# A change to a kernel

A Trainium2 kernel in raw Bass. Each change is traced through the code before it is run; then its result is given, and at the end why.

## The inputs

From the reference program:

~~~python
kernel_name = 'mk_gnn_ffn_d1_gnn_r64_2a4c4d'
~~~

The reference program's inputs, by name, type and shape:

~~~text
x: float32 [50000, 256]
src: int32 [25000]
dst: int32 [25000]
L0_gnn_W1: float32 [256, 256]
L0_gnn_b1: float32 [256]
L0_gnn_W2: float32 [256, 256]
L0_gnn_b2: float32 [256]
L0_gnn_W3: float32 [256, 256]
L0_gnn_b3: float32 [256]
L0_ffn_attention_mask: float32 [8, 1, 1, 64]
L0_ffn_wr: float32 [256, 1]
L0_ffn_br: float32 [1]
L0_ffn_w1: float32 [256, 1024]
L0_ffn_b1: float32 [1024]
L0_ffn_w2: float32 [1024, 256]
L0_ffn_b2: float32 [256]
~~~

## The kernel

This version passes the check below. Parts that the changes do not touch are left out, as marked.

~~~python
from contextlib import ExitStack
import concourse.bass as bass
from concourse import mybir
ALU = mybir.AluOpType
ACT = mybir.ActivationFunctionType
AX_X = mybir.AxisListType.X
F32 = mybir.dt.float32
F32R = mybir.dt.float32r
F16 = mybir.dt.float16
I32 = mybir.dt.int32
RMAX = bass.bass_isa.ReduceOp.max
P = 128
RING = 4
WARM = 12
EPS = 1e-5
FAR = 1 << 20
class At:
    def __init__(self, group, off):
        self.n = group * RING + off
        self.slot = off % RING
        self.two = off % 2
        self.round = group + off // RING
def steps(eng, count, stages, peel=0):
    stages = [s if len(s) == 3 else (*s, None) for s in stages]
    def one(group, off, static):
        for stage, lag, only in stages:
            if only is not None and (off - lag) % RING != only:
                continue
            if static and not 0 <= off - lag < count:
                continue
            stage(At(group, off - lag))
    for v in range(WARM):
        one(0, v, True)
    with eng.Fori(WARM // RING, count // RING - peel) as group:
        for off in range(RING):
            one(group, off, False)
    lags = max(lag for _, lag, _ in stages)
    for v in range(count - RING * peel, count + lags):
        one(0, v, True)
# ... lines 40 to 42 left out
def alone(eng, sem, value):
    if not isinstance(value, int):
        eng.wait_ge(sem, value)
        eng.sem_inc(PASSED[0], 1)
    elif value > 0:
        eng.wait_ge(sem, value)
PASSED = [None]
def gnn_ffn(nc, x, src, dst, W1, b1, W2, b2, W3, b3, wr, br, w1, fb1, w2, fb2, out):
    N, D = x.shape
# ... lines 52 to 54 left out
    ET = -(-E // P)
    NP = -(-N // (2 * P))
    EXT = NP * 2 * P
    ROWS = EXT + ET * P
    COLS = 2 * NP
    HC = COLS // 4
    LAST_P = (N - (NP - 1) * 2 * P) // 2
# ... lines 62 to 65 left out
    DW = D + 8
    PAD_DST = 70000
    assert D == 256 and ET == NP and ET % RING == 0 and TC % 2 == 0 and COLS <= 512 and PAD_DST > ROWS - ET * P
    with ExitStack() as ctx:
        def sb(name, shape, dt=F32):
            return ctx.enter_context(nc.sbuf_tensor(name, shape, dt))
# ... lines 72 to 101 left out
        eps_t = sb("eps_t", [P, 1])
# ... lines 103 to 111 left out
        emit_i = sb("emit_i", [P, ET], I32)
# ... lines 113 to 129 left out
        w_all = sb("w_all", [P, 3 * NP])
# ... lines 131 to 147 left out
        bias = ring("bias", [P, 3, 2 * D])
        wr_row = ring("wr_row", [P, D])
        br_col = ring("br_col", [P, 1])
# ... lines 151 to 173 left out
        mv3 = ring("mv3", [P, RING, 3, 2])
        veps3 = ring("veps3", [P, RING, 3])
# ... lines 176 to 178 left out
        nb = ring("nb", [P, RING, 3, DW])
        x2n = ring("x2n", [P, RING, 3, D])
        dot3 = ring("dot3", [P, RING, 3])
# ... lines 182 to 228 left out
        with phase() as block:
            @block.sync
            def _(sp):
# ... lines 232 to 243 left out
                with sp.If(unsorted > 0):
                    with sp.Fori(0, E // CHUNK) as b:
# ... lines 246 to 249 left out
            def _(pool):
# ... lines 251 to 256 left out
                with pool.If(unsorted > 0):
# ... lines 258 to 260 left out
                    with pool.Fori(0, EC) as c:
                        g.tensor_copy(put_at[0:EP, :], rank_i[0:EP, bass.ds(c, 1)])
                        g.tensor_copy(put_src[0:EP, :], e_src[0:EP, bass.ds(c, 1)])
                        g.tensor_copy(put_dst[0:EP, :], e_dst[0:EP, bass.ds(c, 1)]).then_inc(u_pos, 1)
# ... lines 265 to 275 left out
            def _(dve):
# ... lines 277 to 295 left out
                with dve.If(unsorted > 0):
# ... lines 297 to 300 left out
                    with dve.Fori(0, E // CHUNK) as b:
# ... lines 302 to 304 left out
                        with dve.Fori(0, EC) as c:
                            step = (b * EC + c) * 4 + count[0]
                            v_.tensor_scalar(less[0:EP, :], other_f[0:EP, :], e_dst_f[0:EP, bass.ds(c, 1)], 0.0, ALU.is_lt,
                                             ALU.add, accum_out=n_less[0:EP, 0:1])
                            v_.tensor_scalar(before_it[0:EP, :], other_nf[0:EP, :], e_number[0:EP, bass.ds(c, 1)], None,
                                             ALU.is_lt).then_inc(u_step, 1)
                            alone(dve, u_step, step + 1)
                            v_.scalar_tensor_tensor(out=less[0:EP, :], in0=other_f[0:EP, :],
                                                    scalar=e_dst_f[0:EP, bass.ds(c, 1)], in1=before_it[0:EP, :],
# ... lines 314 to 316 left out
                            v_.tensor_tensor(n_less[0:EP, :], n_less[0:EP, :], n_same[0:EP, :], ALU.add).then_inc(u_step, 1)
                            alone(dve, u_step, step + 3)
                            v_.tensor_tensor(rank_f[0:EP, bass.ds(c, 1)], rank_f[0:EP, bass.ds(c, 1)], n_less[0:EP, :],
                                             ALU.add).then_inc(u_step, 1)
                            alone(dve, u_step, step + 4)
                        v_.tensor_scalar(other_nf[:, :], other_nf[:, :], float(CHUNK), None, ALU.add).then_inc(o_used, 1)
# ... lines 323 to 325 left out
        with phase() as block:
# ... lines 327 to 338 left out
            x_last = x[(NP - 1) * 2 * P:N, :].rearrange("(p s) d -> p (s d)", s=2)
            x_full = x[0:(NP - 1) * 2 * P, :]
            @block.sync
            def _(sp):
# ... lines 343 to 356 left out
                def load_x(v):
                    at_least(sp, p0_norm, v.n - RING + 1)
                    if isinstance(v.n, int) and v.n == NP - 1:
# ... lines 360 to 380 left out
                steps(sp, NP, [(load_dst_rows, 0, 0), (load_x_later, 0)], peel=1)
            @block.gpsimd
            def _(pool):
# ... lines 384 to 398 left out
                g.iota(node_i[:, :], pattern=[[2 * P, NP], [1, 2]], base=1, channel_multiplier=2).then_inc(s_const, 1)
                g.iota(ext_id[:, :], pattern=[[P, ET]], base=EXT, channel_multiplier=1).then_inc(s_const, 1)
                g.memset(eps_t[:, :], EPS).then_inc(s_const, 1)
                g.iota(lin_id[:, :], pattern=[[1, COLS]], base=0, channel_multiplier=COLS).then_inc(s_lin, 1)
                pool.wait_ge(s_inv_st, 16)
                def ask(v):
                    at_least(pool, da_kept, v.n - RING + 1)
                    g.tensor_copy(idx_a[:, v.slot:v.slot + 1], table_i[:, bass.ds(v.n, 1)]).then_inc(da_idx, 1)
# ... lines 407 to 410 left out
                def keep(v):
                    pool.wait_ge(da_got[v.slot], 16 * (v.round + 1))
                    g.tensor_copy(inv_dst[:, bass.ds(v.n, 1)], got_a[:, v.slot:v.slot + 1]).then_inc(da_kept, 1)
# ... lines 414 to 416 left out
                steps(pool, ET, [(root_of, 0), (keep, 3), (ask, 0)])
            @block.scalar
            def _(act):
                act.wait_ge(s_root, 1)
                nc.scalar.activation(inv[:, :], root[:, :], ACT.Sqrt).then_inc(s_root, 1)
                def add_eps(v):
                    act.wait_ge(p0_mv, v.n + 1)
                    nc.scalar.activation(veps[:, v.slot, :], mv[:, v.slot, :, 1], ACT.Identity,
                                         bias=eps_t[:, 0:1]).then_inc(p0_sd, 1)
# ... lines 426 to 432 left out
                steps(act, NP, [(add_eps, 0), (store_same, 1, 1), (store, 2)])
                for s in range(RING):
                    act.wait_ge(p0_st[s], 16 * NP // RING)
                act.wait_ge(so_st, 16 * NP // RING)
            @block.vector
            def _(dve):
# ... lines 439 to 451 left out
                link(v_.scalar_tensor_tensor(out=nat_f[:, 2, :, :], in0=nat_f[:, 2, :, :], scalar=float(FAR),
                                             in1=nat_f[:, 1, :, :], op0=ALU.mult, op1=ALU.add))
# ... lines 454 to 465 left out
                v_.tensor_copy(emit_i[:, :], turned[:, 2, :])
# ... lines 467 to 477 left out
                for k, ids in enumerate((src_i, dst_safe, emit_i, ext_id)):
                    v_.tensor_copy(tile_ids[:, :, k], ids[:, :])
                link(v_.scalar_tensor_tensor(out=table_f[:, :], in0=hi_f[:, :], scalar=float(P), in1=lo_f[:, :],
                                             op0=ALU.mult, op1=ALU.add))
# ... lines 482 to 484 left out
                def hots(v):
                    at_least(dve, s_count, v.n - RING + 1)
                    v_.tensor_scalar(hot_lo[:, v.slot, :], iota_p16[:, :], lo_f[:, bass.ds(v.n, 1)], None, ALU.is_equal)
                    v_.tensor_scalar(hot_hi[:, v.slot, :], iota_c16[:, :], hi_f[:, bass.ds(v.n, 1)], None,
                                     ALU.is_equal).then_inc(s_hot, 1)
                steps(dve, ET, [(hots, 0)])
                dve.wait_ge(s_count, ET)
                v_.tensor_scalar(root[:, :], pW[:, 0:COLS], 1.0, None, ALU.add).then_inc(s_root, 1)
# ... lines 493 to 496 left out
                link(v_.tensor_scalar(half[:, :], half[:, :], -0.5, 1.5, ALU.mult, ALU.add))
# ... lines 498 to 501 left out
                def statistics(v):
# ... lines 503 to 510 left out
                def normalise(v):
                    dve.wait_ge(p0_rs, v.n + 1)
                    v_.tensor_tensor(rstd[:, v.slot, :], rs[:, v.slot, :], inv[:, bass.ds(v.n * 2, 2)],
# ... lines 514 to 520 left out
                def same(v):
                    dve.wait_ge(dr_ld, 16 * (v.round + 1))
                    at_least(dve, so_st, 16 * v.round)
                    v_.tensor_tensor(same_out[:, :, :], dst_row[:, :].rearrange("p (r e) -> p r e", r=RING),
                                     turned[:, 1, bass.ds(v.n, RING)].rearrange("p (r o) -> p r o", o=1).to_broadcast([P, RING, P]),
                                     ALU.is_equal).then_inc(so_done, 1)
                steps(dve, NP, [(statistics, 0), (normalise, 1), (same, 0, 0)])
            @block.tensor
            def _(pe):
# ... lines 530 to 549 left out
                steps(pe, ET, [(tally, 0)])
# ... lines 551 to 563 left out
        (x2_done, x2e_done, xe_b, st_done, mv_done, ve_done, r_pow, r_done, n_done, d_done, w_done, nb_zero, last_step) = (sem(k) for k in (
            "x2_done", "x2e_done", "xe_b", "st_done", "mv_done", "ve_done", "r_pow", "r_done", "n_done", "d_done",
            "w_done", "nb_zero", "last_step"))
        X_LD, X_ST, N_ST, XE_LD, NE_ST, OE_ST = (sems("xr_ld"), sems("out_st"), sems("nb_st"), sems("xe_ld"),
                                                 sems("nbe_st"), sems("oute_st"))
        def total(layer, v):
            return v.n + layer * NP
        def rounds(layer, v):
            return v.round + layer * (NP // RING)
        def turn_pair(pe, layer):
            def stage(v):
# ... lines 575 to 577 left out
                for s in range(2):
                    for k in range(KC):
                        o = (s * KC + k) * P
                        last = nc.tensor.transpose(pT[v.two][:, o:o + P], xin[:, v.slot, o:o + P], ident[:, :])
                last.then_inc(t_done, 1)
            return stage
        def three_passes(out_ps, hi, lo, whi, wlo, add=False):
            for k in range(KC):
                nc.tensor.matmul(out_ps, hi(k), whi(k), start=(k == 0 and not add), stop=False, skip_group_check=add)
                nc.tensor.matmul(out_ps, hi(k), wlo(k), start=False, stop=False, skip_group_check=add)
                last = nc.tensor.matmul(out_ps, lo(k), whi(k), start=False, stop=(k == KC - 1), skip_group_check=add)
            return last
        def multiply_pair(pe, layer):
            def stage(v):
# ... lines 592 to 595 left out
                else:
                    if isinstance(v.n, int) and v.n < 2:
                        pe.wait_ge(z_done, 2 * NP)
                    at_least(pe, x2_done, v.n - 1)
                    pe.wait_ge(X_LD[v.slot], 16 * (v.round + 1))
                    nc.tensor.matmul(pO[v.two][:, :], ident[:, :], xres[:, v.slot, :], start=True, stop=False,
                                     skip_group_check=True)
                    nc.tensor.matmul(pO[v.two][:, :], one_r[0:2, :], bias_mix[0:2, :], start=False, stop=False,
                                     skip_group_check=True)
                for s in range(2):
                    last = three_passes(pO[v.two][:, s * D:(s + 1) * D],
                                        lambda k: xt_hi[:, v.two, s, k, :], lambda k: xt_lo[:, v.two, s, k, :],
# ... lines 608 to 619 left out
        def turn_tile(pe, layer):
            def stage(v):
# ... lines 622 to 624 left out
                for k in range(KC):
                    last = nc.tensor.transpose(pE[:, k * P:(k + 1) * P], tot[:, v.two, k * P:(k + 1) * P], ident[:, :])
                last.then_inc(et_done, 1)
            return stage
        def multiply_tile(pe, layer):
            def stage(v):
# ... lines 631 to 633 left out
                three_passes(pZ[:, 0:D], lambda k: et_hi[:, v.two, k, :], lambda k: et_lo[:, v.two, k, :],
                             lambda k: w_hi[:, layer, k, :], lambda k: w_lo[:, layer, k, :]).then_inc(pz_done, 1)
            return stage
        def high_pair(act, layer):
            def stage(v):
                n = total(layer, v)
                act.wait_ge(t_done, n + 1)
                at_least(act, o_done, n - 1)
                nc.scalar.activation(xt_hi[:, v.two, :, :, :].rearrange("p s k c -> p (s k c)"), pT[v.two][:, :],
                                     ACT.Copy).then_inc(xh_done, 1)
            return stage
        def low_pair(dve, layer):
            def stage(v):
                n = total(layer, v)
                dve.wait_ge(xh_done, n + 1)
                nc.vector.tensor_tensor(xt_lo[:, v.two, :, :, :].rearrange("p s k c -> p (s k c)"), pT[v.two][:, :],
                                        xt_hi[:, v.two, :, :, :].rearrange("p s k c -> p (s k c)").bitcast(F32),
                                        ALU.subtract).then_inc(xl_done, 1)
            return stage
        def high_tile(act, layer):
            def stage(v):
                n = total(layer, v)
                act.wait_ge(et_done, n + 1)
                at_least(act, pz_done, n - 1)
                nc.scalar.activation(et_hi[:, v.two, :, :].rearrange("p k c -> p (k c)"), pE[:, 0:D],
                                     ACT.Copy).then_inc(eh_done, 1)
            return stage
        def low_tile(dve, layer):
            def stage(v):
                n = total(layer, v)
                dve.wait_ge(eh_done, n + 1)
                nc.vector.tensor_tensor(et_lo[:, v.two, :, :].rearrange("p k c -> p (k c)"), pE[:, 0:D],
                                        et_hi[:, v.two, :, :].rearrange("p k c -> p (k c)").bitcast(F32),
                                        ALU.subtract).then_inc(el_done, 1)
            return stage
        def carry(dve, layer):
            def stage(v):
                n = total(layer, v)
                dve.wait_ge(M_LD[v.slot], 16 * (rounds(layer, v) + 1))
                if isinstance(v.n, int) and v.n == 0:
                    nc.vector.engine_nop().then_inc(carry_done, 1)
                    return
                dve.wait_ge(sum_done, n)
                nc.vector.scalar_tensor_tensor(out=msg[:, v.slot, :], in0=pS[:, 0:D],
                                               scalar=turned[:, 3, bass.ds(v.n, 1)], in1=msg[:, v.slot, :],
                                               op0=ALU.mult, op1=ALU.add).then_inc(carry_done, 1)
            return stage
        def add_own(dve, layer):
            def stage(v):
                n = total(layer, v)
                if layer == 0:
                    dve.wait_ge(OG_LD[v.slot], 16 * (v.round + 1))
                else:
                    dve.wait_ge(O_LD[v.slot], 16 * (rounds(layer - 1, v) + 1))
                dve.wait_ge(sum_done, n + 1)
                at_least(dve, et_done, n - 1)
                nc.vector.tensor_tensor(tot[:, v.two, :], pS[:, 0:D], own[:, v.slot, :], ALU.add).then_inc(tot_done, 1)
            return stage
        def fetch_first(pool):
            def stage(v):
# ... lines 694 to 697 left out
                g.tensor_copy(ids_now[:, v.slot, :], ids_flat[:, bass.ds(v.n * 4, 4)]).then_inc(i_m, 1)
# ... lines 699 to 709 left out
        def ask_row(pool):
            def stage(v):
# ... lines 712 to 714 left out
                g.tensor_copy(idx_r[:, v.slot:v.slot + 1], src_i[:, bass.ds(v.n, 1)]).then_inc(i_r, 1)
# ... lines 716 to 720 left out
        def fetch_second(pool):
            def stage(v):
                g = nc.gpsimd
                pool.wait_ge(R_LD[v.slot], 16 * (v.round + 1))
                g.tensor_copy(src_row[:, bass.ds(v.n, 1)], got_r[:, v.slot:v.slot + 1]).then_inc(r_kept, 1)
# ... lines 726 to 745 left out
        def stored(eng, layer):
            for s in range(RING):
                if layer == 0:
                    eng.wait_ge(p0_st[s], 16 * NP // RING)
                else:
                    eng.wait_ge(G_ST[s], 16 * layer * NP // RING)
# ... lines 752 to 754 left out
        with phase() as block:
            @block.sync
            def _(sp):
# ... lines 758 to 760 left out
                for l, b in enumerate((b1, b2, b3)):
                    for s in range(2):
                        sp.dma_start(bias[:, l, s * D:(s + 1) * D],
                                     b.rearrange("(o n) -> o n", o=1).to_broadcast([P, D])).then_inc(b_got, 16)
                sp.dma_start(wr_row[:, :], wr.rearrange("n o -> o n").to_broadcast([P, D])).then_inc(b_got, 16)
                sp.dma_start(br_col[:, :], br.rearrange("(o n) -> o n", o=1).to_broadcast([P, 1])).then_inc(b_got, 16)
# ... lines 767 to 771 left out
                for layer in range(2):
                    stored(sp, layer)
                    own_stage = [(load_own(sp, layer), 0)] if layer else []
                    steps(sp, NP, [(load_pair(sp, layer), 0), (load_same(sp, layer), 0), *own_stage,
                                   (store_tile(layer), 6)])
            @block.gpsimd
            def _(pool):
                stored(pool, 0)
                steps(pool, ET, [(fetch_first(pool), 0)])
# ... lines 781 to 783 left out
                steps(pool, ET, [(fetch_second(pool), 2), (ask_row(pool), 0)])
            @block.tensor
            def _(pe):
                for layer in range(2):
                    steps(pe, NP, [(turn_pair(pe, layer), 0), (multiply_pair(pe, layer), 1), (sum_tile(pe, layer), 0),
                                   (turn_tile(pe, layer), 1), (multiply_tile(pe, layer), 2)])
            @block.scalar
            def _(act):
                nc.scalar.preload_act_table(ACT.Gelu_apprx_tanh)
                def gelu_pair(layer):
                    def stage(v):
# ... lines 795 to 797 left out
                        nc.scalar.activation(gout[:, v.slot, :], zb[:, v.two, :], ACT.Gelu_apprx_tanh).then_inc(h_done, 1)
# ... lines 799 to 804 left out
                def gelu_tile(layer):
                    def stage(v):
# ... lines 807 to 809 left out
                        nc.scalar.activation(eh[:, v.two, :], ez[:, v.two, :], ACT.Gelu_apprx_tanh).then_inc(eg_done, 1)
                    return stage
                for layer in range(2):
                    steps(act, NP, [(high_pair(act, layer), 0), (gelu_tile(layer), 4), (gelu_pair(layer), 3),
                                    (store_pair(layer), 4), (high_tile(act, layer), 1)])
                for s in range(RING):
                    act.wait_ge(G_ST[s], 16 * 2 * NP // RING)
                    act.wait_ge(E_ST[s], 16 * 2 * ET // RING)
            @block.vector
            def _(dve):
# ... lines 820 to 827 left out
                def bias_pair(layer):
                    def stage(v):
                        n = total(layer, v)
                        dve.wait_ge(o_done, n + 1)
                        at_least(dve, h_done, n - 1)
                        v_.tensor_tensor(zb[:, v.two, :], pO[v.two][:, :], bias[:, layer, :], ALU.add).then_inc(z_done, 1)
                    return stage
                def bias_tile(layer):
                    def stage(v):
                        n = total(layer, v)
                        dve.wait_ge(pz_done, n + 1)
                        at_least(dve, eg_done, n - 1)
                        v_.scalar_tensor_tensor(out=ez[:, v.two, :], in0=pZ[:, 0:D], scalar=inv_dst[:, bass.ds(v.n, 1)],
                                                in1=bias[:, layer, 0:D], op0=ALU.mult, op1=ALU.add).then_inc(ez_done, 1)
                    return stage
                def scale_tile(layer):
                    def stage(v):
                        n = total(layer, v)
                        dve.wait_ge(eg_done, n + 1)
                        at_least(dve, E_ST[v.slot], 16 * rounds(layer, v))
                        v_.tensor_scalar(eo[:, v.slot, :], eh[:, v.two, :], inv_dst[:, bass.ds(v.n, 1)], None,
# ... lines 849 to 856 stand in the diff
        normed3 = normed[EXT:ROWS, :].rearrange("(t p) d -> t p d", p=P)
        ext_out3 = ext_out.rearrange("(t p) d -> t p d", p=P)
        L = 2
        def is_last(v):
            return isinstance(v.n, int) and v.n == NP - 1
        with phase() as block:
            @block.sync
            def _(sp):
                stored(sp, L)
                def load_x_pair(v):
                    at_least(sp, o_done, total(L, v) - RING + 1)
                    if is_last(v):
                        sp.dma_start(xres[0:LAST_P, v.slot, :], x_last).then_inc(X_LD[v.slot], 16)
                    else:
                        sp.dma_start(xres[:, v.slot, :], pair_rows(x_full, v.n)).then_inc(X_LD[v.slot], 16)
                def store_normed(v):
                    sp.wait_ge(w_done, v.n + 1)
                    sp.dma_start(pair_rows(normed[0:EXT, :], v.n), nb[:, v.slot, 0:2, :].rearrange("p s d -> p (s d)")
                                  ).then_inc(N_ST[v.slot], 16)
                def store_out(v):
                    sp.wait_ge(n_done, v.n + 1)
                    pair = x2n[:, v.slot, 0:2, :].rearrange("p s d -> p (s d)")
                    if is_last(v):
                        sp.dma_start(out_last, pair[0:LAST_P, :]).then_inc(X_ST[v.slot], 16)
                    else:
                        sp.dma_start(pair_rows(out_full, v.n), pair).then_inc(X_ST[v.slot], 16)
                def store_normed_tile(v):
                    sp.wait_ge(w_done, v.n + 1)
                    sp.dma_start(normed3[v.n], nb[:, v.slot, 2, :]).then_inc(NE_ST[v.slot], 16)
                def store_out_tile(v):
                    sp.wait_ge(n_done, v.n + 1)
                    sp.dma_start(ext_out3[v.n], x2n[:, v.slot, 2, :]).then_inc(OE_ST[v.slot], 16)
                steps(sp, NP, [(load_pair(sp, L), 0), (load_same(sp, L), 0), (load_own(sp, L), 0), (load_x_pair, 0),
# ... lines 890 to 895 stand in the diff
            def _(pool):
                g = nc.gpsimd
                stored(pool, L)
                def fetch_third(v):
                    alone(pool, sum_done, 2 * ET + v.n - RING + 1)
                    g.tensor_copy(idx_m[:, v.slot:v.slot + 1], src_row[:, bass.ds(v.n, 1)]).then_inc(i_m, 1)
                    alone(pool, i_m, ET + v.n + 1)
                    g.indirect_dma_start(out=msg[:, v.slot, :], out_offset=None, in_=rows[2],
                                         in_offset=bass.IndirectOffsetOnAxis(ap=idx_m[:, v.slot:v.slot + 1], axis=0)
                                         ).then_inc(M_LD[v.slot], 16)
                def fetch_residual(v):
                    alone(pool, x2e_done, v.n - RING + 1)
                    g.tensor_copy(idx_s[:, v.slot:v.slot + 1], dst_safe[:, bass.ds(v.n, 1)]).then_inc(i_s, 1)
# ... lines 909 to 912 left out
                def root_of(v):
                    pool.wait_ge(ve_done, v.n + 1)
                    g.tensor_tensor(rs3[:, v.slot, :], veps3[:, v.slot, :], half[:, 0:3], ALU.pow).then_inc(r_pow, 1)
                    pool.wait_ge(r_pow, 2 * v.n + 1)
                    g.tensor_tensor(shift3[:, v.slot, :], mv3[:, v.slot, :, 0], rs3[:, v.slot, :], ALU.mult).then_inc(r_pow, 1)
                    g.tensor_scalar(one_rs3[:, v.slot, :], rs3[:, v.slot, :], 1.0, None, ALU.add)
                    alone(pool, r_pow, 2 * v.n + 2)
                    g.tensor_scalar(shift3[:, v.slot, :], shift3[:, v.slot, :], -1.0, None, ALU.mult).then_inc(r_done, 1)
                def add_bias(v):
                    pool.wait_ge(XE_LD[v.slot], 16 * (v.round + 1))
                    g.tensor_tensor(xe[:, v.slot, :], xe[:, v.slot, :], bias[:, L, 0:D], ALU.add).then_inc(xe_b, 1)
                steps(pool, ET, [(fetch_third, 0), (fetch_residual, 2), (root_of, 6), (add_bias, 3)])
            @block.tensor
            def _(pe):
                pe.wait_ge(nb_zero, 1)
                steps(pe, NP, [(turn_pair(pe, L), 0), (multiply_pair(pe, L), 1), (sum_tile(pe, L), 0),
                               (turn_tile(pe, L), 1), (multiply_tile(pe, L), 2)])
            @block.scalar
            def _(act):
                def keep_pair(v):
                    act.wait_ge(o_done, total(L, v) + 1)
# ... lines 934 to 943 stand in the diff
                    at_least(act, NE_ST[v.slot], 16 * v.round)
                    for s in range(3):
                        last = nc.scalar.activation(nb[:, v.slot, s, 0:D], x2[:, v.slot, s, :], ACT.Identity,
                                                    bias=shift3[:, v.slot, s:s + 1], scale=rs3[:, v.slot, s:s + 1])
                    at_least(act, X_ST[v.slot], 16 * v.round)
                    at_least(act, OE_ST[v.slot], 16 * v.round)
                    for s in range(3):
# ... lines 951 to 967 stand in the diff
                v_.memset(nb[:, :, :, :], 0.0)
                v_.tensor_copy(one_r[:, :], ones[:, :])
                v_.tensor_copy(bias_hi[:, :], bias[:, L, :]).then_inc(last_step, 1)
                dve.wait_ge(last_step, 1)
                v_.tensor_tensor(bias_mix[:, :], bias[:, L, :], bias_hi[:, :].bitcast(F32), ALU.subtract).then_inc(last_step, 1)
                dve.wait_ge(last_step, 2)
                v_.tensor_copy(bias_mix[0:1, :], bias_hi[0:1, :]).then_inc(nb_zero, 1)
                dve.wait_ge(nb_zero, 1)
                def residual_tile(v):
                    dve.wait_ge(xe_b, v.n + 1)
                    at_least(dve, n_done, v.n - RING + 1)
                    dve.wait_ge(pz_done, total(L, v) + 1)
                    v_.scalar_tensor_tensor(out=x2[:, v.slot, 2, :], in0=pZ[:, 0:D], scalar=inv_dst[:, bass.ds(v.n, 1)],
                                            in1=xe[:, v.slot, :], op0=ALU.mult, op1=ALU.add).then_inc(x2e_done, 1)
                def statistics(v):
# ... lines 983 to 985 left out
                        last = v_.bn_stats(stats3[:, v.slot, s, :], x2[:, v.slot, s, :])
                    last.then_inc(st_done, 1)
                def aggregate(v):
                    alone(dve, st_done, v.n + 1)
                    for s in range(3):
                        last = v_.bn_aggr(mv3[:, v.slot, s, :], stats3[:, v.slot, s, :])
                    last.then_inc(mv_done, 1)
                def route(v):
                    dve.wait_ge(n_done, v.n + 1)
                    at_least(dve, w_done, v.n - RING + 1)
                    at_least(dve, d_done, v.n)
                    for s in range(3):
                        last = v_.scalar_tensor_tensor(out=junk[:, s, :], in0=nb[:, v.slot, s, 0:D], scalar=1.0,
# ... lines 999 to 1006 stand in the diff
            def _(pool):
                nc.clear_and_free_semaphores(semaphores)
        PASSED[0] = sem("passed_on")
        CAND = 3 * NP
        w_flag = sb("w_flag", [P, CAND], I32)
        least = sb("least", [P, CAND])
        number = sb("number", [P, NP, 3])
        w_flag_f = w_flag[:, :].bitcast(F32)
        in_edges = sb("in_edges", [P, COLS])
        bits = sb("bits", [P, 32], I32)
        shifts = sb("shifts", [P, 32], I32)
        digits = sb("digits", [P, 16, 3], I32)
        digits_f = sb("digits_f", [P, 16, 3])
# ... lines 1020 to 1031 left out
        enough = sb("enough", [P, 3], I32)
        keys = sb("keys", [P, CAND])
        turns_i = sb("turns_i", [P, 1], I32)
        BASE = K_SEL // (P * 8) + 1
        SPILL = 4
        REST = -(-CAND // 8) - BASE - SPILL
        ALL = BASE + SPILL + REST + 1
        lists = sb("lists", [P, ALL * 8])
        lists_i = sb("lists_i", [P, ALL * 8], I32)
        none = sb("none", [P, ALL * 8])
        spill_dram = dram("spill_dram", (2 * P * SPILL * 8,))
        spill = sb("spill", [P, SPILL * 8])
        spread = sb("spread", [P, SPILL * 8])
        top8 = sb("top8", [P, 8])
# ... lines 1046 to 1053 stand in the diff
        f2_in = sb("f2_in", [P, FH, D])
        f2_hi = sb("f2_hi", [P, FH, D], F32R)
        f2_lo = sb("f2_lo", [P, FH, D], F32R)
        fb1_col = sb("fb1_col", [P, FH])
        fb2_row = sb("fb2_row", [P, D])
        ask_i = sb("ask_i", [P, 2, RING], I32)
        put_i = sb("put_i", [P, 2, RING], I32)
        at_row = sb("at_row", [P, 2, RING], I32)
        nx = sb("nx", [P, 2, RING, DW])
        wq = sb("wq", [P, 2, RING])
        fx_hi = sb("fx_hi", [P, 2, KC, 4 * P], F32R)
        fx_lo = sb("fx_lo", [P, 2, KC, 4 * P], F32R)
        hid = sb("hid", [P, 2, 4 * P])
        hid_hi = sb("hid_hi", [P, 4, 4 * P], F32R)
        hid_lo = sb("hid_lo", [P, 4, 4 * P], F32R)
        y_sum = sb("y_sum", [P, 2, D])
        y = sb("y", [P, 2, RING, D])
        OX_LD, OI, OX_ST = sems("ox_ld"), sem("ox_i"), sems("ox_st")
        (f_got, f_split, c_step, c_cnt, c_tot, c_bits, c_ready, c_take, c_spill, c_spill_st, c_spread,
         c_lift) = (sem(k) for k in (
            "f_got", "f_split", "c_step", "c_cnt", "c_tot", "c_bits", "c_ready", "c_take", "c_spill", "c_spill_st",
            "c_spread", "c_lift"))
        ext_quads = ext_out.rearrange("(g r p) d -> g p r d", r=RING, p=P)
        QUADS = ET // RING
        NUMBER_DIGITS = -(-N.bit_length() // 2)
        with phase() as block:
            @block.sync
            def _(sp):
                sp.dma_start(f1_in[:, :, :], w1.rearrange("(k p) n -> p k n", p=P)).then_inc(f_got, 16)
                sp.dma_start(f2_in[:, :, :], w2.rearrange("(k p) n -> p k n", p=P)).then_inc(f_got, 16)
# ... lines 1084 to 1098 stand in the diff
                nc.scalar.activation(f1_hi[:, :, :].rearrange("p k n -> p (k n)"),
                                     f1_in[:, :, :].rearrange("p k n -> p (k n)"), ACT.Copy).then_inc(f_split, 1)
                nc.scalar.activation(f2_hi[:, :, :].rearrange("p k n -> p (k n)"),
                                     f2_in[:, :, :].rearrange("p k n -> p (k n)"), ACT.Copy).then_inc(f_split, 1)
                SW = SPILL * 8
                act.wait_ge(c_spill, 1)
                for half in range(2):
                    act.dma_start(spill_dram[half * P * SW:(half + 1) * P * SW].rearrange("(p r) -> p r", r=SW),
                                  spill[:, :]).then_inc(c_spill_st, 16)
                act.wait_ge(c_spill_st, 32)
                diagonal = bass.AP(tensor=spill_dram.tensor, offset=spill_dram.offset, ap=[[SW, P], [SW + 1, SW]])
                with nc.allow_non_contiguous_dma(reason="a few thousand spilled keys"):
                    act.dma_start(spread[:, :], diagonal).then_inc(c_spread, 16)
            @block.gpsimd
            def _(pool):
                g = nc.gpsimd
                g.memset(bits[:, :], 1).then_inc(c_bits, 1)
                g.iota(shifts[:, :], pattern=[[-1, 32]], base=31, channel_multiplier=0).then_inc(c_bits, 1)
                def put_quad(q, uses, n):
# ... lines 1118 to 1141 stand in the diff
                with pe.Fori(0, 16) as b:
                    pe.wait_ge(c_cnt, b + 1)
                    t_.matmul(pS[:, 0:3], ones[:, :], cnt[:, :], start=True, stop=True).then_inc(c_tot, 1)
                pe.wait_ge(c_cnt, 17)
                t_.matmul(pS[:, 0:1], ones[:, :], cnt[:, 0:1], start=True, stop=True).then_inc(c_tot, 1)
                with pe.Fori(0, NUMBER_DIGITS) as b:
                    pe.wait_ge(c_cnt, b + 18)
                    t_.matmul(pS[:, 0:3], ones[:, :], cnt[:, :], start=True, stop=True).then_inc(c_tot, 1)
                pe.wait_ge(c_cnt, 18 + NUMBER_DIGITS)
                for k in range(2):
                    last = t_.transpose(pT[0][0:1, k * P:(k + 1) * P], counts[:, k:k + 1], ident[:, :])
                last.then_inc(c_tot, 1)
            @block.vector
            def _(dve):
# ... lines 1156 to 1171 left out
                v_.tensor_scalar(number[:, :, 2], turned[:, 2, :], 1.0, None, ALU.add)
                link(v_.tensor_scalar(in_edges[:, :], root[:, :], 1.5, float(FAR), ALU.is_ge, ALU.mult))
                link(v_.tensor_tensor(number[:, :, 0:2], number[:, :, 0:2],
                                      in_edges[:, :].rearrange("p (j s) -> p j s", s=2), ALU.add))
                numbers = number[:, :, :].rearrange("p j s -> p (j s)")
                link(v_.tensor_scalar(w_flag[:, :], numbers, float(N), None, ALU.is_gt))
                link(v_.copy_predicated(w_all[:, :], w_flag[:, :], least[:, :]))
# ... lines 1179 to 1186 left out
                with dve.Fori(0, 16) as b:
                    before = b * SEARCH + count[0]
                    v_.tensor_tensor(cand[:, :], best[:, 0:1].to_broadcast([P, 3]), digits_flat[:, bass.ds(b * 3, 3)],
# ... lines 1190 to 1194 left out
                    for k in range(3):
                        last = v_.tensor_scalar(ge3[k][:, :], w_all[:, :], thresh[:, k:k + 1].bitcast(F32), 0.0, ALU.is_ge,
                                                ALU.add, accum_out=cnt[:, k:k + 1])
# ... lines 1198 to 1208 left out
                v_.tensor_scalar(heavier[:, :], w_all[:, :], thresh[:, 0:1].bitcast(F32), 0.0, ALU.is_gt, ALU.add,
                                 accum_out=cnt[:, 0:1])
                v_.tensor_scalar(equal[:, :], w_all[:, :], thresh[:, 0:1].bitcast(F32), None,
                                 ALU.is_equal).then_inc(c_cnt, 1)
                v_.memset(upto[:, :], 0.0)
                link(v_.tensor_scalar(equal_no[:, :], numbers, -float(FAR), None, ALU.add))
                link(v_.tensor_tensor(equal_no[:, :], equal_no[:, :], equal[:, :], ALU.mult))
                link(v_.tensor_scalar(equal_no[:, :], equal_no[:, :], float(FAR), None, ALU.add))
                dve.wait_ge(c_tot, 17)
                link(v_.tensor_scalar(need[:, :], pS[:, 0:1], -1.0, float(K_SEL), ALU.mult, ALU.add))
                scratch = (keys, equal, w_flag_f)
                with dve.Fori(0, NUMBER_DIGITS) as b:
                    before = b * 3 + count[0]
                    digit = digits_f_flat[:, bass.ds((b + (16 - NUMBER_DIGITS)) * 3, 3)]
                    v_.tensor_scalar(upto_cand[:, :], digit, upto[:, 0:1], None, ALU.add).then_inc(c_step, 1)
                    alone(dve, c_step, before + 1)
                    for k in range(3):
                        last = v_.tensor_scalar(scratch[k][:, :], equal_no[:, :], upto_cand[:, k:k + 1], 0.0, ALU.is_le, ALU.add,
# ... lines 1227 to 1239 left out
                link(v_.tensor_scalar(upto_cand[:, 0:1], upto[:, :], 1.0, None, ALU.add))
                link(v_.tensor_scalar(equal[:, :], equal_no[:, :], upto_cand[:, 0:1], None, ALU.is_le))
                link(v_.tensor_tensor(heavier[:, :], heavier[:, :], equal[:, :], ALU.add))
                link(v_.tensor_tensor(keys[:, :], heavier[:, :], numbers, ALU.mult))
                with dve.Fori(0, BASE) as t:
                    v_.max(top8[:, :], keys[:, :]).then_inc(c_take, 1)
                    alone(dve, c_take, t * 2 + 1)
                    v_.tensor_copy(lists[:, bass.ds(t * 8, 8)], top8[:, :])
# ... lines 1248 to 1259 left out
                link(v_.tensor_scalar(equal[:, :], keys[:, :], 0.0, 0.0, ALU.is_gt, ALU.add, accum_out=counts[:, 0:1]))
                v_.tensor_scalar(equal[:, 0:SPILL * 8], spread[:, :], 0.0, 0.0, ALU.is_gt, ALU.add,
# ... lines 1262 to 1266 left out
                link(v_.tensor_scalar(tallies_i[0:1, 0:2], tallies[0:1, 0:2], 7.0, None, ALU.add))
                link(v_.tensor_scalar(tallies_i[0:1, 0:2], tallies_i[0:1, 0:2], 3, None, ALU.logical_shift_right))
                link(v_.tensor_copy(tallies[0:1, 0:2], tallies_i[0:1, 0:2]))
                v_.tensor_tensor(tallies[0:1, 2:3], tallies[0:1, 0:1], tallies[0:1, 1:2], ALU.add).then_inc(c_cnt, 1)
                dve.wait_ge(c_cnt, 19 + NUMBER_DIGITS)
                link(v_.tensor_scalar(turns_i[0:1, :], tallies[0:1, 2:3], float(BASE - 1), None, ALU.add))
# ... lines 1273 to 1280 left out
                with dve.If(rest_turns > 0):
                    with dve.Fori(0, rest_turns) as t:
                        v_.max(top8[:, :], keys[:, :]).then_inc(c_take, 1)
                        alone(dve, c_take, t * 2 + (taken + 1))
                        v_.tensor_copy(lists[:, bass.ds((t + spread_turns) * 8 + BASE * 8, 8)], top8[:, :])
# ... lines 1286 to 1288 left out
                v_.scalar_tensor_tensor(out=lists_i[:, :], in0=lists[:, :], scalar=-1.0, in1=none[:, :],
                                        op0=ALU.add, op1=ALU.add)
# ... lines 1291 to 1300 left out
        def turns(eng, body):
            n = eng.value_load(turns_i[0:1, 0:1], min_val=MIN_TURNS - 1, max_val=MAX_TURNS - 1)
            body(0)
            with eng.Fori(0, n) as t:
                body(t + 1)
            return n
        with phase() as block:
            @block.gpsimd
            def _(pool):
                g = nc.gpsimd
                def fetch(t, k):
# ... lines 1312 to 1316 left out
                    g.tensor_copy(ask_i[:, k, :], lists_i[:, bass.ds(t * 8 + k * RING, RING)]).then_inc(q_idx, 1)
# ... lines 1318 to 1329 left out
                def put(t, k):
                    for r in range(RING):
                        alone(pool, y_done, (t * 2 + k) * RING + r + 1)
                        g.indirect_dma_start(out=out, out_offset=bass.IndirectOffsetOnAxis(ap=put_i[:, k, r:r + 1], axis=0),
                                             in_=y[:, k, r, :], in_offset=None, bounds_check=N - 1, oob_is_err=False,
                                             compute_op=ALU.add).then_inc(Y_ST[k], 16)
# ... lines 1336 to 1400 left out
            def _(act):
# ... lines 1402 to 1407 left out
                def gelu(t, k, f):
# ... lines 1409 to 1411 left out
                    nc.scalar.activation(hid[:, f % 2, :], pA[f % 2][:, :], ACT.Gelu_apprx_tanh,
                                         bias=fb1_col[:, f:f + 1]).then_inc(act_done, 1)
# ... lines 1414 to 1425 left out
            def _(dve):
# ... lines 1427 to 1439 left out
                def weigh(t, k):
                    q = t * 2 + k
                    dve.wait_ge(l2_done, (q + 1) * FH)
                    dve.wait_ge(Y_FREE[k], t + 1)
                    for r in range(RING):
                        bank = pY[k][r // 2][:, (r % 2) * D:(r % 2 + 1) * D]
                        v_.tensor_tensor(y_sum[:, r % 2, :], bank, fb2_row[:, :], ALU.add).then_inc(y_add, 1)
                        alone(dve, y_add, q * RING + r + 1)
                        v_.tensor_scalar(y[:, k, r, :], y_sum[:, r % 2, :], wq[:, k, r:r + 1], None,
                                         ALU.mult).then_inc(y_done, 1)
                low_rows(0, 0)
                def turn_body(t):
                    for k in range(2):
                        for f in range(FH):
                            low_hidden(t, k, f)
                            if f == 2:
                                if k:
                                    weigh(t, 0)
                                elif not isinstance(t, int):
                                    weigh(t - 1, 1)
# ... lines 1460 to 1462 left out
                weigh(last_turn, 1)
# ... lines 1464 to 1480 left out
~~~

## The check

Each version is built for the chip and then run in the instruction-level simulator with its race detector on. The run must end, and the outputs must be finite and agree with the reference within bounds. A version can fail by a data race, a semaphore race, a deadlock, NaN or inf, wrong values, a read of memory that it has not written, or a refusal by the build. The simulator fills memory that was never written with NaN and refuses most reads of bytes that still belong to an earlier tile. The race detector takes semaphore waits and drains, with what follows from them, as order. Queue order serves between TensorE's matmuls and transposes, except in the row-tile case below; on another engine it does not order a compute instruction's write after an earlier compute instruction's read, whatever the distance. It also counts as data races, when nothing orders them, two engines on one PSUM bank and 32-partition quadrant, reads included; two matmuls from different row tiles of one tiling mode into one bank and quadrant; and two Pool instructions in which different Q7 cores both read or both write the same 16 partitions, the cores being counted from each operand's start partition. A wait on an engine's compute instruction covers its earlier compute instructions. Most reads of SBUF or PSUM bytes last written under another tensor's name are refused, padding included.

## Change 1, to the kernel above

~~~diff
--- before.py
+++ after.py
@@ -849,8 +849,8 @@
                                          ALU.mult).then_inc(eo_done, 1)
                     return stage
                 for layer in range(2):
-                    steps(dve, NP, [(add_own(dve, layer), 1), (carry(dve, layer), 0), (low_tile(dve, layer), 2),
-                                    (low_pair(dve, layer), 0), (bias_tile(layer), 3), (bias_pair(layer), 2),
+                    steps(dve, NP, [(low_pair(dve, layer), 1), (add_own(dve, layer), 1), (carry(dve, layer), 0),
+                                    (low_tile(dve, layer), 2), (bias_tile(layer), 3), (bias_pair(layer), 2),
                                     (scale_tile(layer), 5)])
         out_full = out[0:(NP - 1) * 2 * P, :]
         out_last = out[(NP - 1) * 2 * P:N, :].rearrange("(p s) d -> p (s d)", s=2)
@@ -890,6 +890,8 @@
                                (store_out, 7), (store_out_tile, 7),
                                (store_normed, 8), (store_normed_tile, 8)], peel=1)
                 for s in range(RING):
+                    sp.wait_ge(X_ST[s], 16 * NP // RING)
+                    sp.wait_ge(N_ST[s], 16 * NP // RING)
                     sp.wait_ge(NE_ST[s], 16 * ET // RING)
                     sp.wait_ge(OE_ST[s], 16 * ET // RING)
             @block.gpsimd
@@ -934,10 +936,6 @@
                     at_least(act, n_done, v.n - RING + 1)
                     nc.scalar.activation(x2[:, v.slot, 0:2, :].rearrange("p s d -> p (s d)"), pO[v.two][:, :],
                                          ACT.Copy).then_inc(x2_done, 1)
-                def add_eps(v):
-                    act.wait_ge(mv_done, v.n + 1)
-                    nc.scalar.activation(veps3[:, v.slot, :], mv3[:, v.slot, :, 1], ACT.Identity,
-                                         bias=eps_t[:, 0:1]).then_inc(ve_done, 1)
                 def normalise(v):
                     act.wait_ge(r_done, v.n + 1)
                     at_least(act, N_ST[v.slot], 16 * v.round)
@@ -951,17 +949,7 @@
                         last = nc.scalar.activation(x2n[:, v.slot, s, :], x2[:, v.slot, s, :], ACT.Identity,
                                                     bias=shift3[:, v.slot, s:s + 1], scale=one_rs3[:, v.slot, s:s + 1])
                     last.then_inc(n_done, 1)
-                def weigh(v):
-                    act.wait_ge(d_done, v.n + 1)
-                    nc.scalar.activation(w_all[:, bass.ds(v.n * 3, 3)], dot3[:, v.slot, :], ACT.Identity,
-                                         bias=br_col[:, 0:1])
-                    nc.scalar.activation(nb[:, v.slot, :, D], dot3[:, v.slot, :], ACT.Identity,
-                                         bias=br_col[:, 0:1]).then_inc(w_done, 1)
-                steps(act, NP, [(keep_pair, 3), (high_pair(act, L), 0), (add_eps, 5), (normalise, 6), (high_tile(act, L), 1),
-                                (weigh, 7)])
-                for s in range(RING):
-                    act.wait_ge(X_ST[s], 16 * NP // RING)
-                    act.wait_ge(N_ST[s], 16 * NP // RING)
+                steps(act, NP, [(keep_pair, 3), (high_pair(act, L), 0), (normalise, 6), (high_tile(act, L), 1)])
             @block.vector
             def _(dve):
                 v_ = nc.vector
@@ -999,8 +987,16 @@
                                                        in1=wr_row[:, :], op0=ALU.mult, op1=ALU.mult,
                                                        accum_out=dot3[:, v.slot, s:s + 1])
                     last.then_inc(d_done, 1)
-                steps(dve, NP, [(add_own(dve, L), 1), (carry(dve, L), 0), (route, 7), (low_tile(dve, L), 2),
-                                (low_pair(dve, L), 0), (statistics, 4), (residual_tile, 3), (aggregate, 4)])
+                def add_eps(v):
+                    dve.wait_ge(mv_done, v.n + 1)
+                    v_.tensor_scalar(veps3[:, v.slot, :], mv3[:, v.slot, :, 1], EPS, None, ALU.add).then_inc(ve_done, 1)
+                def weigh(v):
+                    dve.wait_ge(d_done, v.n + 1)
+                    v_.tensor_scalar(w_all[:, bass.ds(v.n * 3, 3)], dot3[:, v.slot, :], br_col[:, 0:1], None, ALU.add)
+                    v_.tensor_scalar(nb[:, v.slot, :, D], dot3[:, v.slot, :], br_col[:, 0:1], None, ALU.add
+                                     ).then_inc(w_done, 1)
+                steps(dve, NP, [(add_own(dve, L), 1), (carry(dve, L), 0), (add_eps, 5), (route, 7), (low_tile(dve, L), 2),
+                                (low_pair(dve, L), 0), (statistics, 4), (weigh, 7), (residual_tile, 3), (aggregate, 4)])
         rings.close()
         with phase() as block:
             @block.gpsimd
@@ -1046,8 +1042,8 @@
         counts = sb("counts", [P, 2])
         tallies = sb("tallies", [P, 3])
         tallies_i = sb("tallies_i", [P, 2], I32)
-        ext_t = sb("ext_t", [P, 2, RING, D])
-        idx_o = sb("idx_o", [P, 2 * RING], I32)
+        ext_t = sb("ext_t", [P, 3, RING, D])
+        idx_o = sb("idx_o", [P, 3 * RING], I32)
         f1_in = sb("f1_in", [P, KC, H])
         f1_hi = sb("f1_hi", [P, KC, H], F32R)
         f1_lo = sb("f1_lo", [P, KC, H], F32R)
@@ -1084,15 +1080,16 @@
                 with nc.allow_non_contiguous_dma(reason="a bias to columns"):
                     sp.dma_start(fb1_col[:, :], fb1.rearrange("(k p) -> p k", p=P)).then_inc(f_got, 16)
                 sp.dma_start(fb2_row[:, :], fb2.rearrange("(o n) -> o n", o=1).to_broadcast([P, D])).then_inc(f_got, 16)
-                for q in range(2):
+                for q in range(3):
                     sp.dma_start(ext_t[:, q, :, :], ext_quads[q]).then_inc(OX_LD[q], 16)
-                with sp.Fori(1, QUADS // 2) as two:
-                    for q in range(2):
-                        sp.wait_ge(OX_ST[q], two * 16 * RING)
-                        sp.dma_start(ext_t[:, q, :, :], ext_quads[two * 2 + q]).then_inc(OX_LD[q], 16)
-                if QUADS % 2:
-                    sp.wait_ge(OX_ST[0], QUADS // 2 * 16 * RING)
-                    sp.dma_start(ext_t[:, 0, :, :], ext_quads[QUADS - 1]).then_inc(OX_LD[0], 16)
+                def reload(q, uses, n):
+                    sp.wait_ge(OX_ST[q], uses * (16 * RING))
+                    sp.dma_start(ext_t[:, q, :, :], ext_quads[n]).then_inc(OX_LD[q], 16)
+                with sp.Fori(1, QUADS // 3) as three:
+                    for q in range(3):
+                        reload(q, three, three * 3 + q)
+                for q in range(QUADS % 3):
+                    reload(q, QUADS // 3, QUADS // 3 * 3 + q)
             @block.scalar
             def _(act):
                 act.wait_ge(f_got, 16 * 4)
@@ -1118,24 +1115,22 @@
                     pool.wait_ge(OX_LD[q], (uses + 1) * 16)
                     if not isinstance(uses, int) or uses:
                         pool.wait_ge(OX_ST[q], uses * 16 * RING)
-                    for r in range(RING):
-                        slot = q * RING + r
-                        g.tensor_copy(idx_o[:, slot:slot + 1], emit_i[:, bass.ds(n * RING + r, 1)]).then_inc(OI, 1)
-                    alone(pool, OI, (n + 1) * RING)
+                    g.tensor_copy(idx_o[:, q * RING:(q + 1) * RING], emit_i[:, bass.ds(n * RING, RING)]).then_inc(OI, 1)
+                    alone(pool, OI, n + 1)
                     for r in range(RING):
                         slot = q * RING + r
                         g.indirect_dma_start(out=out, out_offset=bass.IndirectOffsetOnAxis(ap=idx_o[:, slot:slot + 1], axis=0),
                                              in_=ext_t[:, q, r, :], in_offset=None, bounds_check=N - 1,
                                              oob_is_err=False).then_inc(OX_ST[q], 16)
-                for q in range(2):
+                for q in range(3):
                     put_quad(q, 0, q)
-                with pool.Fori(1, QUADS // 2) as two:
-                    for q in range(2):
-                        put_quad(q, two, two * 2 + q)
-                if QUADS % 2:
-                    put_quad(0, QUADS // 2, QUADS - 1)
-                for q in range(2):
-                    pool.wait_ge(OX_ST[q], (QUADS + 1 - q) // 2 * 16 * RING)
+                with pool.Fori(1, QUADS // 3) as three:
+                    for q in range(3):
+                        put_quad(q, three, three * 3 + q)
+                for q in range(QUADS % 3):
+                    put_quad(q, QUADS // 3, QUADS // 3 * 3 + q)
+                for q in range(3):
+                    pool.wait_ge(OX_ST[q], (QUADS + 2 - q) // 3 * 16 * RING)
             @block.tensor
             def _(pe):
                 t_ = nc.tensor
~~~

### Trace

**Step 1. The diff, hunk by hunk.**
- Layers 0 and 1, DVE: `low_pair` goes from lag 0 to lag 1 and to the head of the list (pT, xt_hi, xt_lo, xh_done, xl_done).
- Last layer, SP tail: waits on X_ST and N_ST are added.
- ACT: `add_eps` (mv3, veps3, mv_done, ve_done), `weigh` (dot3, w_all, nb column D, br_col, d_done, w_done) and the tail waits on X_ST and N_ST go.
- DVE: `add_eps` at lag 5 and `weigh` at lag 7 appear as `tensor_scalar`.
- ext_t grows from 2 to 3 quads, idx_o from 8 to 12 columns.
- SP loads three quads, then `reload`. Pool's `put_quad` makes one copy of 4 ids, OI counts quads, and the rotation is modulo 3.

**Step 2. Can the later `low_pair` close a cycle?** At trip v, PE does turn_pair(v), multiply_pair(v-1), sum_tile(v), turn_tile(v-1), multiply_tile(v-2). multiply_pair(v-1) needs low_pair(v-1), now first in DVE trip v. DVE trip v-1 ends with bias_tile(v-4), bias_pair(v-3), scale_tile(v-6), whose PE producers are in trips v-2 and earlier. low_pair(v-1) needs xh_done v, from ACT trip v-1, which needs t_done v from PE trip v-1 and o_done v-2, from multiply_pair(v-3). carry(v) follows and releases sum_tile(v). low_tile(v-2) needs high_tile(v-2), ACT trip v-1, fed by turn_tile(v-2) in PE trip v-1. First trips: v=0 has only carry(0); v=1 has low_pair(0), add_own(0), carry(1), matching multiply_pair(0). At v=NP low_pair(NP-1) runs in the static tail. No cycle. The waits of turn_pair are left out; even one on the preceding low_pair would be met at the head of DVE trip v.

**Step 3. Does xt_lo lose its protection?** low_pair(n) overwrites what multiply_pair(n-2) read. It waits `xh_done, n + 1`, and high_pair(n) waited `o_done, n - 1`, so the read is done. Inside the loop, off=0 with lag 1 gives slot 3, two 1, round group-1: consistent. The pair add_own(v-1) then carry(v) keeps its order.

**Step 4. veps3 and mv3 after the move.** add_eps(v-5) waits `mv_done, v.n + 1`; aggregate(v-5) ran in DVE trip v-1. It overwrites veps3 of v-9, read by root_of(v-9) on Pool. In trip v-1, route(v-8) waited n_done v-7; ACT's normalise(v-8) waited r_done v-7, so root_of(v-8) is done.
mv3 is now read by DVE and rewritten by DVE, where queue order does not serve. aggregate(v-4) overwrites slot v-8. route(v-7), earlier in the trip, waits n_done v-6, hence r_done v-6, hence ve_done v-6: add_eps(v-8) is complete, as is the Pool read of mv3.

**Step 5. What did ve_done carry while it came from ACT?** Pool's root_of(n+4) overwrites rs3, shift3 and one_rs3 of slot n, which ACT reads in normalise(n). Formerly ve_done on ACT covered earlier ACT work. Now add_eps(n+4) stands in DVE trip n+9; route(n+1) in trip n+8 waited n_done n+2. normalise(n) is therefore before ve_done n+5, and Pool's `wait_ge(ve_done, v.n + 1)` inherits it.
ACT also loses its direct view of mv_done. keep_pair(n+4) overwrites x2 read by statistics(n); its n_done n+1 leads to r_done, ve_done, mv_done, st_done.

**Step 6. `weigh` on DVE.** For n=5, route(5) increments d_done to 6, and weigh(5) waits for 6 later in the same trip 12. No other engine is needed, so it cannot stall. dot3 slot 1 is rewritten by route(9), which waits w_done 6: both reads of weigh(5) are covered, since the increment is on the second. nb column D of slot 1 was read by the stores of n=1; normalise(5) waited N_ST and NE_ST on ACT before n_done 6, and route waited on that. The initial `memset(nb)` is behind `nb_zero`, which DVE waits for. store_normed(5) waits w_done 6, which carries ACT's columns through n_done. normalise(9) overwrites nb after N_ST, so after the store and route(5).

**Step 7. Operands.** veps3, dot3, w_all and nb slices are all 3 elements per partition in SBUF F32; br_col is [P,1], loaded in the earlier phase. An immediate EPS, or a pointer scalar, is legal for a Vector tensor-scalar. All tensors span 128 partitions, so start quadrants agree. A register-valued wait right before an instruction is used elsewhere on DVE. Both weights use the same add, so w_all and nb agree as before.

**Step 8. Cycle in the last layer?** DVE trip v: add_eps(v-5) is satisfied by trip v-1. route(v-7) needs normalise(v-7), ACT trip v-1, needing root_of(v-7), Pool trip v-1, needing add_eps(v-7), DVE trip v-2. That ACT trip first runs keep_pair(v-4), with o_done v-3 from PE trip v-3, and high_pair(v-1), from PE trip v-1. statistics(v-4) needs keep_pair(v-4). low_pair(v) needs high_pair(v), then turn_pair(v), after PE trip v-1, whose needs lie in DVE trip v-1. It turns over.

**Step 9. The moved tail waits.** Each slot gets NP/4 stores from SP, of 16 each; the new waits ask 16*NP//RING, exactly that, with NP divisible by 4. They come after all stores are issued, so rings are not released before the DMAs read them.

**Step 10. Rotation by three.** Take QUADS=64 as an example. SP loads 0,1,2; Fori(1,21) runs 1..20: first trip n=3,4,5, middle trip 10 n=30,31,32, last 60,61,62; tail reload(0,21,63) waits OX_ST[0] for 21*64=1344. Each use adds 4*16=64, so that means all 21 uses landed. The next use's puts need OX_LD[q], so no later increment can fill the count. Pool follows with the same n. Final waits: 66//3=22, 65//3=21, 64//3=21, summing to 64. QUADS%3 of 0 or 2 also works: 66 gives 22,22,22; 65 gives 22,22,21. `sems` gives at least indices 0..2, as RING slots are indexed elsewhere.

**Step 11. Ids.** The copy moves emit_i[4n..4n+3] to idx_o[4q..4q+3], one OI per quad, in order n=0,1,2; `alone(pool, OI, n + 1)` is exact. Overwriting idx_o waits OX_ST[q] uses*64, after the DMAs that read it.
Do three quads of unordered scatters into `out` add a conflict? Quads n and n-1 were already in flight together, and each row id is emitted for one tile row, the others falling beyond N-1; the full derivation of emit_i is left out.

**Step 12. Space.** ext_t adds 4*256*4 = 4096 bytes and idx_o 16 bytes per partition. Most allocations that decide the total are left out, so the sum cannot be formed; it remains a modest risk.

**Step 13. Weighing.** No fault follows from the printed lines. The riskiest new access is Pool's overwrite of rs3/shift3 against ACT's reads, closed by route's `dve.wait_ge(n_done, v.n + 1)` one trip before add_eps. The remaining risk is SBUF space and unseen waits. The forecast is that the version will pass.

Verdict before the run: it passes the check (chance of passing: 86 in 100).

### Result

The version passed the check.

## Why change 1 passed

A near version failed with a semaphore race:

~~~text
SemaphoreRace: Pool (I-7536) clears semaphore 232:out_st3 from 784 to 0 but is not ordered after these increments of it, which may then land after it:
  SP (I-5343) (incremented it to 784)
~~~

From that version to this one:

~~~diff
--- before.py
+++ after.py
@@ -891,4 +891,6 @@
                                (store_normed, 8), (store_normed_tile, 8)], peel=1)
                 for s in range(RING):
+                    sp.wait_ge(X_ST[s], 16 * NP // RING)
+                    sp.wait_ge(N_ST[s], 16 * NP // RING)
                     sp.wait_ge(NE_ST[s], 16 * ET // RING)
                     sp.wait_ge(OE_ST[s], 16 * ET // RING)
~~~

The easiest place to break was the removal of ACT's tail loop with `act.wait_ge(X_ST[s], 16 * NP // RING)` and the matching wait on `N_ST`. SP issues these stores, but the only other waits on `X_ST` are ACT's in `normalise`, `at_least(act, X_ST[v.slot], 16 * v.round)`.

The message's 784 is 16*49, so NP is 196 and the last round is 48. That wait reaches at most 768. The final store of each slot has no in-loop consumer.

In the near version nothing waited for 784 on `out_st3`, so Pool's `nc.clear_and_free_semaphores(semaphores)` was not ordered after SP's last increment. The passing version lets SP wait for 784 on every `X_ST` and `N_ST` slot before its block ends. That count is exact, and all stores have been issued by then.

The waits on `OE_ST` and `NE_ST` did not stand in for the one on `out_st3`. The Trainium skill's DMA page says that completion is not FIFO per issuing engine. The deciding rule, that a clear must be ordered after every increment, comes from the message. The message names `out_st3`; the in-loop waits of `nb_st` also stop at 768, but no printed message shows the same exposure of it.

On a chip. No chip run of this version is shown, and a pass in the simulator leaves that open.

The trace in hindsight. The forecast was right. Step 9 decided it: it matched the new waits to the stores of each slot, and the count, 784 with NP at 196, is exact. Step 9 gave only ring release as the purpose and did not mention the semaphore clear, which is what the near version failed on; step 13 ranked another access as riskiest. With QUADS at 49, step 10's rotation gives final uses 17, 16 and 16, summing to 49. The pass settles the space doubt of step 12 and, for the checker, the scatter question of step 11. Step 2 rested partly on the left-out waits of `turn_pair`, step 11 on the left-out derivation of `emit_i`.

To carry over. When a change drops an engine's tail waits on DMA semaphores, check that some engine still waits for each semaphore's full final count before it is cleared; in-loop waits for slot reuse stop one round short, and a wait on a different DMA's semaphore need not cover it.
